# Two-layer graph attention kernel: shorter preparation phase, high/low feature split overlapped with the first chunk, and edge conversion issued one group ahead

A Trainium2 kernel in raw Bass, reviewed for correctness before it was run.

## The reference

~~~python
import numpy as np
import jax
import jax.numpy as jnp
def _softmax(x, axis=-1):
    return jax.nn.softmax(x, axis=axis)
def _gelu(x):
    return jax.nn.gelu(x, approximate=True)
def _silu(x):
    return jax.nn.silu(x)
def _sigmoid(x):
    return jax.nn.sigmoid(x)
def _layernorm(x, axis=-1, eps=1e-05):
    m = jnp.mean(x, axis=axis, keepdims=True)
    v = jnp.var(x, axis=axis, keepdims=True)
    return (x - m) / jnp.sqrt(v + eps)
def _scatter_add(tgt, idx, src, axis=0):
    return tgt.at[idx].add(src)
def _segment_sum(src, seg, n):
    return jax.ops.segment_sum(src, seg, n)
kernel_name = 'mk_adj_preln_d2_adj_r2_c60171'
def setup_inputs(seed: int=0):
    np.random.seed(seed)
    _w = jnp.asarray
    def _rec_inputs():
        import jax
        import jax.numpy as jnp
        _gk = jax.random.key(seed)
        x = -0.000929 + 1 * jax.random.normal(jax.random.fold_in(_gk, 1), (8192, 128), jnp.float32)
        _a = jax.random.bernoulli(jax.random.fold_in(_gk, 2), 0.000976562, (8192, 8192))
        adj = _a.astype(jnp.int32)
        return (x, adj)
    x, adj = _rec_inputs()
    def _L0_gnn_setup():
        import jax, jax.numpy as jnp
        import numpy as np
        NEG_INF = -9000000000000000.0
        ALPHA = 0.2
        key = jax.random.key(seed)
        k1, k2, k3, k4 = jax.random.split(key, 4)
        N, F_in, F_out = (4096, 128, 128)
        x = jax.random.normal(k1, (N, F_in), dtype=jnp.float32)
        adj = jax.random.randint(k2, (N, N), 0, 2, dtype=jnp.int32)
        W = jax.random.normal(k3, (F_in, F_out), dtype=jnp.float32) * (1.0 / np.sqrt(F_in))
        a = jax.random.normal(k4, (2 * F_out, 1), dtype=jnp.float32) * (1.0 / np.sqrt(2 * F_out))
        return {'x': x, 'adj': adj, 'W': W, 'a': a}
    _L0_gnn_all = _L0_gnn_setup()
    _L0_gnn_in = {k: v for k, v in _L0_gnn_all.items() if k in ('W', 'a')}
    del _L0_gnn_all
    def _L1_gnn_setup():
        import jax, jax.numpy as jnp
        import numpy as np
        ALPHA = 0.2
        NEG_BIG = -9000000000000000.0
        key = jax.random.key(seed)
        k1, k2, k3, k4 = jax.random.split(key, 4)
        N, F_IN, F_OUT = (4096, 128, 128)
        h = jax.random.normal(k1, (N, F_IN), dtype=jnp.float32)
        adj = jax.random.randint(k2, (N, N), 0, 2, dtype=jnp.int32)
        W = jax.random.normal(k3, (F_IN, F_OUT), dtype=jnp.float32) * (1.0 / np.sqrt(F_IN))
        a = jax.random.normal(k4, (2 * F_OUT, 1), dtype=jnp.float32) * (1.0 / np.sqrt(2 * F_OUT))
        return {'h': h, 'adj': adj, 'W': W, 'a': a}
    _L1_gnn_all = _L1_gnn_setup()
    _L1_gnn_in = {k: v for k, v in _L1_gnn_all.items() if k in ('W', 'a')}
    del _L1_gnn_all
    return {'x': x, 'adj': adj, 'L0_gnn_W': _L0_gnn_in['W'], 'L0_gnn_a': _L0_gnn_in['a'], 'L1_gnn_W': _L1_gnn_in['W'], 'L1_gnn_a': _L1_gnn_in['a']}
def reference(x, adj, L0_gnn_W, L0_gnn_a, L1_gnn_W, L1_gnn_a):
    import jax
    import jax.numpy as jnp
    def _L0_gnn_ref(x, adj, W, a):
        import jax, jax.numpy as jnp
        import numpy as np
        NEG_INF = -9000000000000000.0
        ALPHA = 0.2
        h = x @ W
        F_out = h.shape[1]
        a_src = a[:F_out, 0]
        a_dst = a[F_out:, 0]
        s_src = h @ a_src
        s_dst = h @ a_dst
        e = jax.nn.leaky_relu(s_src[:, None] + s_dst[None, :], negative_slope=ALPHA)
        e = jnp.where(adj > 0, e, jnp.float32(NEG_INF))
        attention = jax.nn.softmax(e, axis=1)
        h_prime = attention @ h
        return h_prime
    def _L1_gnn_ref(h, adj, W, a):
        import jax, jax.numpy as jnp
        import numpy as np
        ALPHA = 0.2
        NEG_BIG = -9000000000000000.0
        Wh = h @ W
        F_out = Wh.shape[1]
        a1 = a[:F_out, 0]
        a2 = a[F_out:, 0]
        e = (Wh @ a1)[:, None] + (Wh @ a2)[None, :]
        e = jnp.where(e >= 0, e, ALPHA * e)
        scores = jnp.where(adj > 0, e, NEG_BIG)
        attention = jax.nn.softmax(scores, axis=1)
        return attention @ Wh
    h = jnp.maximum(_layernorm(x, axis=-1), 0.0)
    x = x + _L0_gnn_ref(h, adj, L0_gnn_W, L0_gnn_a)
    h = jnp.maximum(_layernorm(x, axis=-1), 0.0)
    x = x + _L1_gnn_ref(h, adj, L1_gnn_W, L1_gnn_a)
    return x
_drawn_inputs = setup_inputs
def setup_inputs(seed=0):
    import zlib
    import numpy as np
    out = dict(_drawn_inputs(seed))
    spreads = {}
    factors = {}
    for name, (base, spread) in spreads.items():
        noise = np.random.default_rng([zlib.crc32(name.encode()), seed]).standard_normal(out[name].shape)
        drawn = base * np.exp(spread * noise) if base else spread * noise
        out[name] = jnp.asarray(drawn.astype(out[name].dtype))
    for name, factor in factors.items():
        out[name] = (out[name] * factor).astype(out[name].dtype)
    return out
~~~

## The kernel before

This version passed the check below.

~~~python
from contextlib import ExitStack
import concourse.bass as bass
from concourse import mybir
P = 128
ALU = mybir.AluOpType
ACT = mybir.ActivationFunctionType
F32 = mybir.dt.float32
F16 = mybir.dt.float16
BF16 = mybir.dt.bfloat16
I32 = mybir.dt.int32
AX_X = mybir.AxisListType.X
RMAX = bass.bass_isa.ReduceOp.max
RADD = bass.bass_isa.ReduceOp.add
SLOPE = 0.2
LN_EPS = 1e-5
STEEP = 2.0 ** 100
EXPONENT_BITS = 0x7F800000
ONE_SQUARED_BITS = float(0x7F000000)
LEAST_NORMAL_BITS = float(0x00800000)
FP16_ROOM = 2500.0
RING = 4
JG = 2
IB = 8
QUAD = 4
def gat2_kernel(nc, x, adj, W, WT, a, out):
    N, F = x.shape
    LAYERS = W.shape[0]
    T = N // P
    CHUNKS = T // IB
    CW = IB * P
    GROUPS = T // JG
    ROUNDS = GROUPS // RING
    QUADS = T // QUAD
    FD = F + 1
    DVE_STEPS = 14
    assert F == P and T % IB == 0 and GROUPS % RING == 0 and ROUNDS >= 3 and QUADS % 2 == 0
    x_tiles = x.rearrange("(t p) f -> p t f", p=P)
    out_tiles = out.rearrange("(t p) f -> p t f", p=P)
    with ExitStack() as ctx:
        def sb(name, shape, dt=F32):
            return ctx.enter_context(nc.sbuf_tensor(name, shape, dt))
        def sem(name):
            return ctx.enter_context(nc.semaphore(name))
        X = sb("X", [P, T, F])
        sbc = sb("sbc", [P, N])
        G = sb("G", [P, T, 4, FD], F16)
        adj_ring = sb("adj_ring", [P, RING, JG, CW], I32)
        rings = sb("rings", [P, T * F])
        h = rings[:, :].rearrange("p (t f) -> p t f", f=F)
        half = T * F // 2
        maskA = rings[:, 0:half].bitcast(BF16).rearrange("p (s q i) -> p s q i", s=RING, q=JG)
        maskB = rings[:, half:2 * half].bitcast(BF16).rearrange("p (s q i) -> p s q i", s=RING, q=JG)
        scratch = sb("scratch", [P, IB * FD + IB * F])
        comb = scratch[:, 0:IB * FD].rearrange("p (b f) -> p b f", f=FD)
        lone = scratch[:, IB * FD:].rearrange("p (b f) -> p b f", f=F)
        hn = [scratch[:, k * QUAD * F:(k + 1) * QUAD * F].rearrange("p (t f) -> p t f", f=F) for k in range(2)]
        hnT = [scratch[:, (2 + k) * QUAD * F:(3 + k) * QUAD * F] for k in range(2)]
        stats = scratch[:, 0:T * 6].rearrange("p (t s) -> p t s", s=6)
        moments = scratch[:, T * 6:T * 8].rearrange("p (t s) -> p t s", s=2)
        Wc = sb("Wc", [P, F])
        WTc = sb("WTc", [P, F])
        ac = sb("ac", [P, 2])
        rep = sb("rep", [P, F])
        Wsrc = sb("Wsrc", [P, F])
        Wa = sb("Wa", [P, 2])
        ident = sb("ident", [P, P])
        mean_h = sb("mean_h", [P, F])
        small = [sb(f"small{n}", [P, T]) for n in range(2)]
        rstd = sb("rstd", [P, T])
        shift = sb("shift", [P, T])
        sd = sb("sd", [P, T, 2])
        steep_d = sb("steep_d", [P, T])
        R = sb("R", [P, T])
        wA = sb("wA", [P, T])
        wB = sb("wB", [P, T])
        cA = sb("cA", [P, T], I32)
        icA = sb("icA", [P, T], I32)
        wAq = sb("wAq", [P, T])
        wBq = sb("wBq", [P, T])
        hsum = sb("hsum", [P, QUADS])
        col = sb("col", [P, 8])
        top_d, D, fro, fro_all, q0, hs = (col[:, n:n + 1] for n in range(6))
        q = sb("q", [P, 1], I32)
        no_nb = sb("no_nb", [P, IB])
        den_q = sb("den_q", [P, IB])
        inv = sb("inv", [P, IB])
        acc = ctx.enter_context(nc.psum_tensor("acc", [P, IB, 512], F32))
        w_landed = sem("w_landed")
        x_landed = sem("x_landed")
        adj_landed = [sem(f"adj_landed{k}") for k in range(RING)]
        stored = sem("stored")
        ident_made = sem("ident_made")
        dve_step = sem("dve_step")
        w_ready = sem("w_ready")
        wa_in_psum = sem("wa_in_psum")
        fro_ready = sem("fro_ready")
        fro_summed = sem("fro_summed")
        var_ready = sem("var_ready")
        sqrt_ready = sem("sqrt_ready")
        rstd_ready = sem("rstd_ready")
        hn_ready = sem("hn_ready")
        transposed = sem("transposed")
        hnT_ready = sem("hnT_ready")
        projected = sem("projected")
        quad_free = sem("quad_free")
        wa_ready = sem("wa_ready")
        stats_made = sem("stats_made")
        moments_made = sem("moments_made")
        top_ready = sem("top_ready")
        D_ready = sem("D_ready")
        exp_in = sem("exp_in")
        exp_ready = sem("exp_ready")
        hs_ready = sem("hs_ready")
        mean_in_psum = sem("mean_in_psum")
        scales_ready = sem("scales_ready")
        highA_ready = sem("highA_ready")
        highB_ready = sem("highB_ready")
        parts_ready = sem("parts_ready")
        relu_done = sem("relu_done")
        conv_done = sem("conv_done")
        a_made = sem("a_made")
        ab_ready = sem("ab_ready")
        ab_free = sem("ab_free")
        acc_ready = sem("acc_ready")
        bank_free = sem("bank_free")
        b_scaled = sem("b_scaled")
        comb_ready = sem("comb_ready")
        no_nb_ready = sem("no_nb_ready")
        den_ready = sem("den_ready")
        inv_ready = sem("inv_ready")
        o_ready = sem("o_ready")
        lone_ready = sem("lone_ready")
        lone_added = sem("lone_added")
        x_done = sem("x_done")
        def settle(eng, value):
            value = eng.snap(eng.to_reg(value))
            eng.wait_ge(x_landed, 16 * CHUNKS)
            return value
        block = ctx.enter_context(nc.Block())
        @block.sync
        def _(sp):
            for c in range(CHUNKS):
                sp.dma_start(X[:, c * IB:(c + 1) * IB, :], x_tiles[:, c * IB:(c + 1) * IB, :]).then_inc(x_landed, 16)
            def load_round(layer, r):
                for k in range(RING):
                    if layer is not None:
                        sp.wait_ge(conv_done, (layer * CHUNKS * ROUNDS + r - 1) * RING + k + 1)
                    sp.dma_start(adj_ring[:, k, :, :].rearrange("p q i -> p (q i)"),
                                 adj[bass.ds(r * RING + k, 1), :, :].rearrange("o p n -> (o p) n"))\
                      .then_inc(adj_landed[k], 16)
            def load_weights(layer):
                if layer is not None:
                    sp.wait_ge(parts_ready, layer * QUADS)
                l = 0 if layer is None else layer
                sp.dma_start(Wc[:, :], W[l, :, :]).then_inc(w_landed, 16)
                sp.dma_start(WTc[:, :], WT[l, :, :]).then_inc(w_landed, 16)
                sp.dma_start(ac[:, :], a[l, :, :]).then_inc(w_landed, 16)
            load_weights(None)
            load_round(None, 0)
            with sp.Fori(1, CHUNKS * ROUNDS) as r:
                load_round(0, r)
            for layer in range(1, LAYERS):
                load_weights(layer)
                with sp.Fori(0, CHUNKS * ROUNDS) as r:
                    load_round(layer, r)
            with sp.Fori(0, CHUNKS) as c:
                sp.wait_ge(x_done, c + ((LAYERS - 1) * CHUNKS + 2))
                sp.dma_start(out_tiles[:, bass.ds(c * IB, IB), :], X[:, bass.ds(c * IB, IB), :]).then_inc(stored, 16)
            sp.wait_ge(stored, 16 * CHUNKS)
        @block.gpsimd
        def _(pool):
            nc.gpsimd.memset(ident[:, :], 0.0).then_inc(ident_made, 1)
            pool.wait_ge(ident_made, 1)
            nc.gpsimd.affine_select(out=ident[:, :], in_=ident[:, :], compare_op=ALU.not_equal, fill=1.0,
                                    base=0, pattern=[[-1, P]], channel_multiplier=1).then_inc(ident_made, 1)
            pool.sem_inc(x_done, 1)
            with pool.Fori(0, LAYERS) as l:
                pool.wait_ge(fro_ready, settle(pool, l + 1))
                nc.gpsimd.partition_all_reduce(fro_all, fro, P, RADD).then_inc(fro_summed, 1)
                pool.wait_ge(top_ready, settle(pool, l + 1))
                nc.gpsimd.partition_all_reduce(D, top_d, P, RMAX).then_inc(D_ready, 1)
                pool.wait_ge(scales_ready, settle(pool, l + 1))
                with pool.Fori(0, QUADS) as n:
                    t0 = n * QUAD
                    nc.gpsimd.tensor_tensor(G[:, bass.ds(t0, QUAD), 2, 0:F], h[:, bass.ds(t0, QUAD), :],
                                            wBq[:, bass.ds(t0, QUAD)].unsqueeze(2).to_broadcast([P, QUAD, F]),
                                            ALU.mult).then_inc(highB_ready, 1)
                with pool.Fori(0, CHUNKS) as c:
                    n = l * CHUNKS + c
                    rows = X[:, bass.ds(c * IB, IB), :]
                    pool.wait_ge(inv_ready, n + 1)
                    nc.gpsimd.tensor_tensor(lone, no_nb[:, :].unsqueeze(2).to_broadcast([P, IB, F]),
                                            mean_h[:, :].unsqueeze(1).to_broadcast([P, IB, F]),
                                            ALU.mult).then_inc(lone_ready, 1)
                    pool.wait_ge(lone_ready, settle(pool, n + 1))
                    nc.gpsimd.tensor_tensor(rows, rows, lone, ALU.add).then_inc(lone_added, 1)
                    pool.wait_ge(lone_added, settle(pool, n + 1))
                    pool.wait_ge(o_ready, n + 1)
                    nc.gpsimd.tensor_tensor(rows, rows, comb[:, :, 0:F], ALU.add).then_inc(x_done, 1)
        @block.scalar
        def _(act):
            def prepare(l):
                act.wait_ge(w_ready, l + 1)
                nc.scalar.activation(rep_junk, Wc[:, :], ACT.Square, accum_out=fro).then_inc(fro_ready, 1)
                act.wait_ge(var_ready, l + 1)
                nc.scalar.activation(small[1][:, :], small[0][:, :], ACT.Sqrt)
                nc.scalar.activation(q0, q0, ACT.Sqrt).then_inc(sqrt_ready, 1)
                act.wait_ge(rstd_ready, settle(act, l + 1))
                with act.Fori(0, QUADS // 2) as m:
                    for k in range(2):
                        n = l * QUADS + m * 2 + k
                        t0 = (m * 2 + k) * QUAD
                        for i in range(QUAD):
                            ins = nc.scalar.activation(hn[k][:, i, :], X[:, bass.ds(t0 + i, 1), :].rearrange("p o f -> p (o f)"),
                                                       ACT.Relu, bias=shift[:, bass.ds(t0 + i, 1)],
                                                       scale=rstd[:, bass.ds(t0 + i, 1)])
                        ins.then_inc(hn_ready, 1)
                        act.wait_ge(transposed, settle(act, n + 1))
                        act.wait_ge(quad_free, n + 1)
                        nc.scalar.activation(hnT[k], acc[:, k, :], ACT.Copy,
                                             accum_out=hsum[:, bass.ds(m * 2 + k, 1)]).then_inc(hnT_ready, 1)
                act.wait_ge(exp_in, l + 1)
                nc.scalar.activation(wA[:, :], small[0][:, :], ACT.Exp)
                nc.scalar.activation(wB[:, :], small[0][:, :], ACT.Exp, scale=SLOPE)
                nc.scalar.activation(R[:, :], small[1][:, :], ACT.Exp).then_inc(exp_ready, 1)
                act.wait_ge(scales_ready, settle(act, l + 1))
                with act.Fori(0, QUADS) as m:
                    for i in range(QUAD):
                        t = m * QUAD + i
                        ins = nc.scalar.activation(G[:, bass.ds(t, 1), 0, 0:F].rearrange("p o f -> p (o f)"),
                                                   h[:, bass.ds(t, 1), :].rearrange("p o f -> p (o f)"),
                                                   ACT.Copy, scale=wAq[:, bass.ds(t, 1)])
                    ins.then_inc(highA_ready, 1)
                act.wait_ge(parts_ready, (l + 1) * QUADS)
            def group(l, c, r, k):
                n = ((l * CHUNKS + c) * ROUNDS + r) * RING + k
                act.wait_ge(ab_free, settle(act, n + 1))
                for j in range(JG):
                    ins = nc.scalar.activation(maskA[:, k, j, :], sbc[:, bass.ds(c * CW, CW)], ACT.Relu,
                                               bias=steep_d[:, bass.ds((r * RING + k) * JG + j, 1)])
                ins.then_inc(relu_done, 1)
            def evacuate(l, c):
                n = l * CHUNKS + c
                act.wait_ge(x_done, n + 1)
                for b in range(IB):
                    if b < IB - 1:
                        act.wait_ge(acc_ready, settle(act, n * (IB - 1) + b + 1))
                    else:
                        act.wait_ge(ab_free, settle(act, (n + 1) * GROUPS + RING))
                    nc.scalar.activation(comb[:, b, :], acc[:, b, FD:2 * FD], ACT.Copy,
                                         scale=R[:, bass.ds(c * IB + b, 1)]).then_inc(b_scaled, 1)
            def normalise(l, c):
                n = l * CHUNKS + c
                act.wait_ge(inv_ready, n + 1)
                for b in range(IB):
                    ins = nc.scalar.activation(comb[:, b, 0:F], comb[:, b, 0:F], ACT.Copy, scale=inv[:, b:b + 1])
                ins.then_inc(o_ready, 1)
            def chunk(l, c, first):
                for k in range(RING):
                    group(l, c, 0, k)
                    if k == 1 and not first:
                        evacuate(l, c - 1)
                if not first:
                    normalise(l, c - 1)
                with act.Fori(1, ROUNDS) as r:
                    for k in range(RING):
                        group(l, c, r, k)
            rep_junk = mean_h[:, :]
            with act.Fori(0, LAYERS) as l:
                prepare(l)
                chunk(l, 0, True)
                with act.Fori(1, CHUNKS) as c:
                    chunk(l, c, False)
                evacuate(l, CHUNKS - 1)
                normalise(l, CHUNKS - 1)
        @block.tensor
        def _(pe):
            def prepare(l):
                pe.wait_ge(w_ready, l + 1)
                nc.tensor.matmul(acc[:, 5, 0:2], WTc[:, :], ac[:, :], start=True, stop=True)
                nc.tensor.matmul(acc[:, 5, F:2 * F], WTc[:, :], rep[:, :], start=True, stop=True)\
                  .then_inc(wa_in_psum, 1)
                pe.wait_ge(wa_ready, settle(pe, l + 1))
                with pe.Fori(0, QUADS // 2) as m:
                    for k in range(2):
                        n = l * QUADS + m * 2 + k
                        pe.wait_ge(hn_ready, n + 1)
                        for i in range(QUAD):
                            ins = nc.tensor.transpose(acc[:, k, i * P:(i + 1) * P], hn[k][:, i, :], ident[:, :])
                        ins.then_inc(transposed, 1)
                        pe.wait_ge(hnT_ready, n + 1)
                        pe.wait_ge(quad_free, n + 1)
                        for i in range(QUAD):
                            nc.tensor.matmul(acc[:, 2 + k, i * F:(i + 1) * F], hnT[k][:, i * P:(i + 1) * P], Wc[:, :],
                                             start=True, stop=True)
                            nc.tensor.matmul(acc[:, 6 + k, 2 * i:2 * i + 2], hnT[k][:, i * P:(i + 1) * P],
                                             Wa[:, :], start=True, stop=True)
                        nc.tensor.matmul(acc[:, 4 + k, :], Wsrc[:, :], hnT[k], start=True, stop=True)\
                          .then_inc(projected, 1)
                pe.wait_ge(hs_ready, l + 1)
                nc.tensor.matmul(acc[:, 7, 0:F], rep[:, :], Wc[:, :], start=True, stop=True).then_inc(mean_in_psum, 1)
                pe.wait_ge(parts_ready, settle(pe, (l + 1) * QUADS))
            def group(l, c, r, k, first=False, last=False):
                n = ((l * CHUNKS + c) * ROUNDS + r) * RING + k
                pe.wait_ge(ab_ready, n + 1)
                for b in range(IB):
                    if first:
                        pe.wait_ge(bank_free, (l * CHUNKS + c) * IB + b + 1)
                    for j in range(JG):
                        t = (r * RING + k) * JG + j
                        for side, mask in enumerate((maskA, maskB)):
                            for part in range(2):
                                ins = nc.tensor.matmul(acc[:, b, side * FD:(side + 1) * FD], mask[:, k, j, b * P:(b + 1) * P],
                                                       G[:, bass.ds(t, 1), 2 * side + part, :].rearrange("p o f -> p (o f)"),
                                                       start=first and j == 0 and side == 0 and part == 0,
                                                       stop=last and j == JG - 1 and part == 1, skip_group_check=True)
                    if last and b < IB - 1:
                        ins.then_inc(acc_ready, 1)
                ins.then_inc(ab_free, 1)
            def chunk(l, c):
                for k in range(RING):
                    group(l, c, 0, k, first=k == 0)
                with pe.Fori(1, ROUNDS - 1) as r:
                    for k in range(RING):
                        group(l, c, r, k)
                for k in range(RING):
                    group(l, c, ROUNDS - 1, k, last=k == RING - 1)
            pe.wait_ge(ident_made, 2)
            pe.sem_inc(ab_free, RING)
            pe.sem_inc(bank_free, IB)
            with pe.Fori(0, LAYERS) as l:
                prepare(l)
                with pe.Fori(0, CHUNKS) as c:
                    chunk(l, c)
        @block.vector
        def _(dve):
            qf = q[:, :].bitcast(F32)
            s_col, d_col = sd[:, :, 0], sd[:, :, 1]
            def prepare(l):
                links = [0]
                def link(ins):
                    links[0] += 1
                    ins.then_inc(dve_step, 1)
                    dve.wait_ge(dve_step, l * DVE_STEPS + links[0])
                dve.wait_ge(x_done, l * CHUNKS + 1)
                dve.wait_ge(x_landed, 16 * CHUNKS)
                dve.wait_ge(w_landed, (l + 1) * 48)
                nc.vector.tensor_copy(rep[:, :], ac[:, 0:1].to_broadcast([P, F])).then_inc(w_ready, 1)
                with dve.Fori(0, T // 8) as m:
                    for i in range(8):
                        t = m * 8 + i
                        ins = nc.vector.bn_stats(stats[:, bass.ds(t, 1), :].rearrange("p o s -> p (o s)"),
                                                 X[:, bass.ds(t, 1), :].rearrange("p o f -> p (o f)"))
                    ins.then_inc(stats_made, 1)
                dve.wait_ge(stats_made, settle(dve, (l + 1) * (T // 8)))
                for t in range(T):
                    ins = nc.vector.bn_aggr(moments[:, t, :], stats[:, t, :])
                ins.then_inc(moments_made, 1)
                dve.wait_ge(moments_made, l + 1)
                nc.vector.tensor_scalar(small[0][:, :], moments[:, :, 1], LN_EPS, None, ALU.add)
                dve.wait_ge(fro_summed, l + 1)
                nc.vector.tensor_scalar(q0, fro_all, 1e-30, None, ALU.max).then_inc(var_ready, 1)
                dve.wait_ge(wa_in_psum, l + 1)
                nc.vector.tensor_copy(Wa[:, :], acc[:, 5, 0:2])
                nc.vector.tensor_copy(Wsrc[:, :], acc[:, 5, F:2 * F]).then_inc(wa_ready, 1)
                dve.wait_ge(sqrt_ready, l + 1)
                link(nc.vector.reciprocal(rstd[:, :], small[1][:, :]))
                link(nc.vector.tensor_tensor(small[1][:, :], rstd[:, :], rstd[:, :], ALU.mult))
                link(nc.vector.tensor_tensor(small[1][:, :], small[1][:, :], small[0][:, :], ALU.mult))
                link(nc.vector.tensor_scalar(small[1][:, :], small[1][:, :], -0.5, 1.5, ALU.mult, ALU.add))
                link(nc.vector.tensor_tensor(rstd[:, :], rstd[:, :], small[1][:, :], ALU.mult))
                nc.vector.scalar_tensor_tensor(shift[:, :], moments[:, :, 0], -1.0, rstd[:, :],
                                               ALU.mult, ALU.mult).then_inc(rstd_ready, 1)
                link(nc.vector.reciprocal(q0, q0))
                link(nc.vector.tensor_scalar(q0, q0, FP16_ROOM, None, ALU.mult))
                nc.vector.tensor_scalar(q[:, :], q0.bitcast(I32), EXPONENT_BITS, None, ALU.bitwise_and)
                with dve.Fori(0, QUADS // 2) as m:
                    for k in range(2):
                        t0 = (m * 2 + k) * QUAD
                        dve.wait_ge(projected, l * QUADS + m * 2 + k + 1)
                        nc.vector.tensor_copy(h[:, bass.ds(t0, QUAD), :].rearrange("p t f -> p (t f)"), acc[:, 2 + k, :])
                        nc.vector.tensor_copy(sd[:, bass.ds(t0, QUAD), :].rearrange("p t f -> p (t f)"),
                                              acc[:, 6 + k, 0:2 * QUAD])
                        nc.vector.tensor_scalar(sbc[:, bass.ds(t0 * P, QUAD * P)], acc[:, 4 + k, :], STEEP, None,
                                                ALU.mult).then_inc(quad_free, 1)
                dve.wait_ge(quad_free, (l + 1) * QUADS + 2)
                nc.vector.tensor_reduce(top_d, d_col, AX_X, ALU.max).then_inc(top_ready, 1)
                link(nc.vector.tensor_reduce(hs, hsum[:, :], AX_X, ALU.add))
                nc.vector.tensor_scalar(rep[:, :], hs.to_broadcast([P, F]), 1.0 / N, None, ALU.mult).then_inc(hs_ready, 1)
                nc.vector.tensor_scalar(steep_d[:, :], d_col, STEEP, None, ALU.mult)
                dve.wait_ge(D_ready, l + 1)
                nc.vector.tensor_scalar(small[0][:, :], d_col, D, None, ALU.subtract)
                link(nc.vector.tensor_scalar(small[1][:, :], s_col, D, SLOPE - 1.0, ALU.add, ALU.mult))
                nc.vector.tensor_scalar(small[1][:, :], small[1][:, :], 0.0, None, ALU.min).then_inc(exp_in, 1)
                dve.wait_ge(exp_ready, l + 1)
                link(nc.vector.tensor_scalar(cA[:, :], wA[:, :].bitcast(I32), EXPONENT_BITS, None, ALU.bitwise_and))
                link(nc.vector.tensor_scalar(cA[:, :], cA[:, :], LEAST_NORMAL_BITS, None, ALU.max))
                link(nc.vector.tensor_scalar(icA[:, :], cA[:, :], -1.0, ONE_SQUARED_BITS, ALU.mult, ALU.add))
                link(nc.vector.tensor_tensor(wA[:, :], wA[:, :], icA[:, :].bitcast(F32), ALU.mult))
                nc.vector.tensor_scalar(wAq[:, :], wA[:, :], qf, None, ALU.mult)
                nc.vector.tensor_scalar(wBq[:, :], wB[:, :], qf, None, ALU.mult).then_inc(scales_ready, 1)
                nc.vector.tensor_copy(G[:, :, 0, F], wA[:, :])
                link(nc.vector.tensor_copy(G[:, :, 2, F], wB[:, :]))
                nc.vector.tensor_tensor(G[:, :, 1, F], wA[:, :], G[:, :, 0, F], ALU.subtract)
                nc.vector.tensor_tensor(G[:, :, 3, F], wB[:, :], G[:, :, 2, F], ALU.subtract)
                dve.wait_ge(mean_in_psum, l + 1)
                nc.vector.tensor_copy(mean_h[:, :], acc[:, 7, 0:F])
                with dve.Fori(0, QUADS) as m:
                    dve.wait_ge(highA_ready, l * QUADS + m + 1)
                    dve.wait_ge(highB_ready, l * QUADS + m + 1)
                    for i in range(QUAD):
                        t = m * QUAD + i
                        for side, w in enumerate((wAq, wBq)):
                            high, low = (G[:, bass.ds(t, 1), 2 * side + part, 0:F].rearrange("p o f -> p (o f)")
                                         for part in range(2))
                            ins = nc.vector.scalar_tensor_tensor(low, h[:, bass.ds(t, 1), :].rearrange("p o f -> p (o f)"),
                                                                 w[:, bass.ds(t, 1)], high, ALU.mult, ALU.subtract)
                    ins.then_inc(parts_ready, 1)
                dve.wait_ge(parts_ready, settle(dve, (l + 1) * QUADS))
                assert links[0] == DVE_STEPS, links[0]
            def group(l, c, r, k):
                done = ((l * CHUNKS + c) * ROUNDS + r)
                n = done * RING + k
                dve.wait_ge(adj_landed[k], done * 16 + 16)
                dve.wait_ge(ab_free, n + 1)
                for j in range(JG):
                    ins = nc.vector.tensor_scalar(maskB[:, k, j, :], adj_ring[:, k, j, :], 0.0,
                                                  cA[:, bass.ds((r * RING + k) * JG + j, 1)].bitcast(F32),
                                                  ALU.is_gt, ALU.mult)
                ins.then_inc(conv_done, 1)
                dve.wait_ge(relu_done, n + 1)
                dve.wait_ge(conv_done, n + 1)
                nc.vector.tensor_tensor(maskA[:, k, :, :], maskA[:, k, :, :], maskB[:, k, :, :], ALU.min).then_inc(a_made, 1)
                dve.wait_ge(a_made, n + 1)
                nc.vector.tensor_tensor(maskB[:, k, :, :], maskA[:, k, :, :], maskB[:, k, :, :], ALU.is_lt)\
                  .then_inc(ab_ready, 1)
            def evacuate(l, c):
                n = l * CHUNKS + c
                for b in range(IB):
                    dve.wait_ge(b_scaled, n * IB + b + 1)
                    nc.vector.tensor_tensor(comb[:, b, :], comb[:, b, :], acc[:, b, 0:FD], ALU.add).then_inc(bank_free, 1)
                dve.wait_ge(bank_free, (n + 2) * IB)
                nc.vector.tensor_scalar(no_nb[:, :], comb[:, :, F], 0.0, None, ALU.is_equal).then_inc(no_nb_ready, 1)
                dve.wait_ge(no_nb_ready, n + 1)
                nc.vector.scalar_tensor_tensor(den_q[:, :], comb[:, :, F], qf, no_nb[:, :], ALU.mult, ALU.add)\
                  .then_inc(den_ready, 1)
                dve.wait_ge(den_ready, n + 1)
                nc.vector.reciprocal(inv[:, :], den_q[:, :]).then_inc(inv_ready, 1)
            def chunk(l, c, first):
                for k in range(RING):
                    group(l, c, 0, k)
                    if k == 1 and not first:
                        evacuate(l, c - 1)
                with dve.Fori(1, ROUNDS) as r:
                    for k in range(RING):
                        group(l, c, r, k)
            dve.sem_inc(quad_free, 2)
            with dve.Fori(0, LAYERS) as l:
                prepare(l)
                chunk(l, 0, True)
                with dve.Fori(1, CHUNKS) as c:
                    chunk(l, c, False)
                evacuate(l, CHUNKS - 1)
    return nc
def kernel(x, adj, L0_gnn_W, L0_gnn_a, L1_gnn_W, L1_gnn_a):
    import numpy as np
    import concourse.bacc as bacc
    from concourse.bass_utils import run_bass_kernel_spmd
    x, adj = np.asarray(x), np.asarray(adj)
    N, F = x.shape
    CW = IB * P
    W = np.stack([np.asarray(L0_gnn_W), np.asarray(L1_gnn_W)])
    a = np.stack([np.asarray(L0_gnn_a), np.asarray(L1_gnn_a)])
    blocks = adj.reshape(N // CW, CW, N // (JG * P), JG, P).transpose(0, 2, 4, 3, 1)
    arrays = {
        "x": np.ascontiguousarray(x),
        "adj": np.ascontiguousarray(blocks).reshape(-1, P, JG * CW),
        "W": np.ascontiguousarray(W),
        "WT": np.ascontiguousarray(W.transpose(0, 2, 1)),
        "a": np.ascontiguousarray(a.reshape(2, 2, F).transpose(0, 2, 1)),
    }
    nc = bacc.Bacc("TRN2", target_bir_lowering=False, num_devices=1)
    args = [nc.dram_tensor(n, v.shape, mybir.dt.from_np(v.dtype), kind="ExternalInput").ap() for n, v in arrays.items()]
    out = nc.dram_tensor("out", x.shape, F32, kind="ExternalOutput").ap()
    gat2_kernel(nc, *args, out)
    r = run_bass_kernel_spmd(nc, [arrays], core_ids=[0])
    return r.results[0]["out"]
~~~

## The change

The change removes serial time around the attention loop. Each input chunk of X lands on its own semaphore, so the statistics start early, and the transposes and projections are software-pipelined over two buffers on ScalarE and TensorE. The fp16 high/low split of the features is made in octets, ordered so that each mask slot's two octets of `h` are released together. This lets the first round of chunk 0 start while the rest of the split is still being made. VectorE also converts the adjacency of the next group between the two dependent mask operations of the current one, with `cA` extended by `JG` columns for the wrap into the next chunk.

~~~diff
--- before.py
+++ after.py
@@ -31,10 +31,11 @@
     GROUPS = T // JG
     ROUNDS = GROUPS // RING
     QUADS = T // QUAD
     FD = F + 1
+    OCTETS = [o for k in range(RING) for o in (k, RING + k)]
     DVE_STEPS = 14
-    assert F == P and T % IB == 0 and GROUPS % RING == 0 and ROUNDS >= 3 and QUADS % 2 == 0
+    assert F == P and T == 2 * RING * IB and GROUPS % RING == 0 and ROUNDS >= 3 and QUADS % 2 == 0
     x_tiles = x.rearrange("(t p) f -> p t f", p=P)
     out_tiles = out.rearrange("(t p) f -> p t f", p=P)
     with ExitStack() as ctx:
         def sb(name, shape, dt=F32):
@@ -72,9 +73,9 @@
         steep_d = sb("steep_d", [P, T])
         R = sb("R", [P, T])
         wA = sb("wA", [P, T])
         wB = sb("wB", [P, T])
-        cA = sb("cA", [P, T], I32)
+        cA = sb("cA", [P, T + JG], I32)
         icA = sb("icA", [P, T], I32)
         wAq = sb("wAq", [P, T])
         wBq = sb("wBq", [P, T])
         hsum = sb("hsum", [P, QUADS])
@@ -85,9 +86,9 @@
         den_q = sb("den_q", [P, IB])
         inv = sb("inv", [P, IB])
         acc = ctx.enter_context(nc.psum_tensor("acc", [P, IB, 512], F32))
         w_landed = sem("w_landed")
-        x_landed = sem("x_landed")
+        x_landed = [sem(f"x_landed{c}") for c in range(CHUNKS)]
         adj_landed = [sem(f"adj_landed{k}") for k in range(RING)]
         stored = sem("stored")
         ident_made = sem("ident_made")
         dve_step = sem("dve_step")
@@ -133,15 +134,13 @@
         lone_added = sem("lone_added")
         x_done = sem("x_done")
         def settle(eng, value):
             value = eng.snap(eng.to_reg(value))
-            eng.wait_ge(x_landed, 16 * CHUNKS)
+            eng.wait_ge(x_landed[0], 16)
             return value
         block = ctx.enter_context(nc.Block())
         @block.sync
         def _(sp):
-            for c in range(CHUNKS):
-                sp.dma_start(X[:, c * IB:(c + 1) * IB, :], x_tiles[:, c * IB:(c + 1) * IB, :]).then_inc(x_landed, 16)
             def load_round(layer, r):
                 for k in range(RING):
                     if layer is not None:
                         sp.wait_ge(conv_done, (layer * CHUNKS * ROUNDS + r - 1) * RING + k + 1)
@@ -149,14 +148,16 @@
                                  adj[bass.ds(r * RING + k, 1), :, :].rearrange("o p n -> (o p) n"))\
                       .then_inc(adj_landed[k], 16)
             def load_weights(layer):
                 if layer is not None:
-                    sp.wait_ge(parts_ready, layer * QUADS)
+                    sp.wait_ge(parts_ready, layer * CHUNKS)
                 l = 0 if layer is None else layer
                 sp.dma_start(Wc[:, :], W[l, :, :]).then_inc(w_landed, 16)
                 sp.dma_start(WTc[:, :], WT[l, :, :]).then_inc(w_landed, 16)
                 sp.dma_start(ac[:, :], a[l, :, :]).then_inc(w_landed, 16)
             load_weights(None)
+            for c in range(CHUNKS):
+                sp.dma_start(X[:, c * IB:(c + 1) * IB, :], x_tiles[:, c * IB:(c + 1) * IB, :]).then_inc(x_landed[c], 16)
             load_round(None, 0)
             with sp.Fori(1, CHUNKS * ROUNDS) as r:
                 load_round(0, r)
             for layer in range(1, LAYERS):
@@ -179,12 +180,12 @@
                 nc.gpsimd.partition_all_reduce(fro_all, fro, P, RADD).then_inc(fro_summed, 1)
                 pool.wait_ge(top_ready, settle(pool, l + 1))
                 nc.gpsimd.partition_all_reduce(D, top_d, P, RMAX).then_inc(D_ready, 1)
                 pool.wait_ge(scales_ready, settle(pool, l + 1))
-                with pool.Fori(0, QUADS) as n:
-                    t0 = n * QUAD
-                    nc.gpsimd.tensor_tensor(G[:, bass.ds(t0, QUAD), 2, 0:F], h[:, bass.ds(t0, QUAD), :],
-                                            wBq[:, bass.ds(t0, QUAD)].unsqueeze(2).to_broadcast([P, QUAD, F]),
+                for o in OCTETS:
+                    t0 = o * IB
+                    nc.gpsimd.tensor_tensor(G[:, t0:t0 + IB, 2, 0:F], h[:, t0:t0 + IB, :],
+                                            wBq[:, t0:t0 + IB].unsqueeze(2).to_broadcast([P, IB, F]),
                                             ALU.mult).then_inc(highB_ready, 1)
                 with pool.Fori(0, CHUNKS) as c:
                     n = l * CHUNKS + c
                     rows = X[:, bass.ds(c * IB, IB), :]
@@ -205,36 +206,45 @@
                 act.wait_ge(var_ready, l + 1)
                 nc.scalar.activation(small[1][:, :], small[0][:, :], ACT.Sqrt)
                 nc.scalar.activation(q0, q0, ACT.Sqrt).then_inc(sqrt_ready, 1)
                 act.wait_ge(rstd_ready, settle(act, l + 1))
-                with act.Fori(0, QUADS // 2) as m:
-                    for k in range(2):
-                        n = l * QUADS + m * 2 + k
-                        t0 = (m * 2 + k) * QUAD
-                        for i in range(QUAD):
-                            ins = nc.scalar.activation(hn[k][:, i, :], X[:, bass.ds(t0 + i, 1), :].rearrange("p o f -> p (o f)"),
-                                                       ACT.Relu, bias=shift[:, bass.ds(t0 + i, 1)],
-                                                       scale=rstd[:, bass.ds(t0 + i, 1)])
-                        ins.then_inc(hn_ready, 1)
-                        act.wait_ge(transposed, settle(act, n + 1))
-                        act.wait_ge(quad_free, n + 1)
-                        nc.scalar.activation(hnT[k], acc[:, k, :], ACT.Copy,
-                                             accum_out=hsum[:, bass.ds(m * 2 + k, 1)]).then_inc(hnT_ready, 1)
+                def normalised(m, k):
+                    t0 = (m * 2 + k) * QUAD
+                    for i in range(QUAD):
+                        ins = nc.scalar.activation(hn[k][:, i, :], X[:, bass.ds(t0 + i, 1), :].rearrange("p o f -> p (o f)"),
+                                                   ACT.Relu, bias=shift[:, bass.ds(t0 + i, 1)],
+                                                   scale=rstd[:, bass.ds(t0 + i, 1)])
+                    ins.then_inc(hn_ready, 1)
+                def from_psum(m, k):
+                    n = l * QUADS + m * 2 + k
+                    act.wait_ge(transposed, settle(act, n + 1))
+                    act.wait_ge(quad_free, n + 1)
+                    nc.scalar.activation(hnT[k], acc[:, k, :], ACT.Copy,
+                                         accum_out=hsum[:, bass.ds(m * 2 + k, 1)]).then_inc(hnT_ready, 1)
+                normalised(0, 0)
+                with act.Fori(0, QUADS // 2 - 1) as m:
+                    normalised(m, 1)
+                    from_psum(m, 0)
+                    normalised(m + 1, 0)
+                    from_psum(m, 1)
+                normalised(QUADS // 2 - 1, 1)
+                from_psum(QUADS // 2 - 1, 0)
+                from_psum(QUADS // 2 - 1, 1)
                 act.wait_ge(exp_in, l + 1)
                 nc.scalar.activation(wA[:, :], small[0][:, :], ACT.Exp)
                 nc.scalar.activation(wB[:, :], small[0][:, :], ACT.Exp, scale=SLOPE)
                 nc.scalar.activation(R[:, :], small[1][:, :], ACT.Exp).then_inc(exp_ready, 1)
-                act.wait_ge(scales_ready, settle(act, l + 1))
-                with act.Fori(0, QUADS) as m:
-                    for i in range(QUAD):
-                        t = m * QUAD + i
-                        ins = nc.scalar.activation(G[:, bass.ds(t, 1), 0, 0:F].rearrange("p o f -> p (o f)"),
-                                                   h[:, bass.ds(t, 1), :].rearrange("p o f -> p (o f)"),
-                                                   ACT.Copy, scale=wAq[:, bass.ds(t, 1)])
-                    ins.then_inc(highA_ready, 1)
-                act.wait_ge(parts_ready, (l + 1) * QUADS)
-            def group(l, c, r, k):
+                act.wait_ge(scales_ready, l + 1)
+                for o in OCTETS[0:4]:
+                    high(o)
+            def high(o):
+                for t in range(o * IB, (o + 1) * IB):
+                    ins = nc.scalar.activation(G[:, t, 0, 0:F], h[:, t, :], ACT.Copy, scale=wAq[:, t:t + 1])
+                ins.then_inc(highA_ready, 1)
+            def group(l, c, r, k, fresh=False):
                 n = ((l * CHUNKS + c) * ROUNDS + r) * RING + k
+                if fresh:
+                    act.wait_ge(parts_ready, l * CHUNKS + 2 * k + 2)
                 act.wait_ge(ab_free, settle(act, n + 1))
                 for j in range(JG):
                     ins = nc.scalar.activation(maskA[:, k, j, :], sbc[:, bass.ds(c * CW, CW)], ACT.Relu,
                                                bias=steep_d[:, bass.ds((r * RING + k) * JG + j, 1)])
@@ -256,9 +266,12 @@
                     ins = nc.scalar.activation(comb[:, b, 0:F], comb[:, b, 0:F], ACT.Copy, scale=inv[:, b:b + 1])
                 ins.then_inc(o_ready, 1)
             def chunk(l, c, first):
                 for k in range(RING):
-                    group(l, c, 0, k)
+                    group(l, c, 0, k, fresh=first)
+                    if first and 2 * k + 4 < CHUNKS:
+                        high(OCTETS[2 * k + 4])
+                        high(OCTETS[2 * k + 5])
                     if k == 1 and not first:
                         evacuate(l, c - 1)
                 if not first:
                     normalise(l, c - 1)
@@ -280,27 +293,35 @@
                 nc.tensor.matmul(acc[:, 5, 0:2], WTc[:, :], ac[:, :], start=True, stop=True)
                 nc.tensor.matmul(acc[:, 5, F:2 * F], WTc[:, :], rep[:, :], start=True, stop=True)\
                   .then_inc(wa_in_psum, 1)
                 pe.wait_ge(wa_ready, settle(pe, l + 1))
-                with pe.Fori(0, QUADS // 2) as m:
-                    for k in range(2):
-                        n = l * QUADS + m * 2 + k
-                        pe.wait_ge(hn_ready, n + 1)
-                        for i in range(QUAD):
-                            ins = nc.tensor.transpose(acc[:, k, i * P:(i + 1) * P], hn[k][:, i, :], ident[:, :])
-                        ins.then_inc(transposed, 1)
-                        pe.wait_ge(hnT_ready, n + 1)
-                        pe.wait_ge(quad_free, n + 1)
-                        for i in range(QUAD):
-                            nc.tensor.matmul(acc[:, 2 + k, i * F:(i + 1) * F], hnT[k][:, i * P:(i + 1) * P], Wc[:, :],
-                                             start=True, stop=True)
-                            nc.tensor.matmul(acc[:, 6 + k, 2 * i:2 * i + 2], hnT[k][:, i * P:(i + 1) * P],
-                                             Wa[:, :], start=True, stop=True)
-                        nc.tensor.matmul(acc[:, 4 + k, :], Wsrc[:, :], hnT[k], start=True, stop=True)\
-                          .then_inc(projected, 1)
+                def transposes(m, k):
+                    pe.wait_ge(hn_ready, l * QUADS + m * 2 + k + 1)
+                    for i in range(QUAD):
+                        ins = nc.tensor.transpose(acc[:, k, i * P:(i + 1) * P], hn[k][:, i, :], ident[:, :])
+                    ins.then_inc(transposed, 1)
+                def projections(m, k):
+                    n = l * QUADS + m * 2 + k
+                    pe.wait_ge(hnT_ready, n + 1)
+                    pe.wait_ge(quad_free, n + 1)
+                    for i in range(QUAD):
+                        nc.tensor.matmul(acc[:, 2 + k, i * F:(i + 1) * F], hnT[k][:, i * P:(i + 1) * P], Wc[:, :],
+                                         start=True, stop=True)
+                        nc.tensor.matmul(acc[:, 6 + k, 2 * i:2 * i + 2], hnT[k][:, i * P:(i + 1) * P],
+                                         Wa[:, :], start=True, stop=True)
+                    nc.tensor.matmul(acc[:, 4 + k, :], Wsrc[:, :], hnT[k], start=True, stop=True)\
+                      .then_inc(projected, 1)
+                transposes(0, 0)
+                with pe.Fori(0, QUADS // 2 - 1) as m:
+                    transposes(m, 1)
+                    projections(m, 0)
+                    transposes(m + 1, 0)
+                    projections(m, 1)
+                transposes(QUADS // 2 - 1, 1)
+                projections(QUADS // 2 - 1, 0)
+                projections(QUADS // 2 - 1, 1)
                 pe.wait_ge(hs_ready, l + 1)
                 nc.tensor.matmul(acc[:, 7, 0:F], rep[:, :], Wc[:, :], start=True, stop=True).then_inc(mean_in_psum, 1)
-                pe.wait_ge(parts_ready, settle(pe, (l + 1) * QUADS))
             def group(l, c, r, k, first=False, last=False):
                 n = ((l * CHUNKS + c) * ROUNDS + r) * RING + k
                 pe.wait_ge(ab_ready, n + 1)
                 for b in range(IB):
@@ -342,18 +363,16 @@
                     links[0] += 1
                     ins.then_inc(dve_step, 1)
                     dve.wait_ge(dve_step, l * DVE_STEPS + links[0])
                 dve.wait_ge(x_done, l * CHUNKS + 1)
-                dve.wait_ge(x_landed, 16 * CHUNKS)
                 dve.wait_ge(w_landed, (l + 1) * 48)
                 nc.vector.tensor_copy(rep[:, :], ac[:, 0:1].to_broadcast([P, F])).then_inc(w_ready, 1)
-                with dve.Fori(0, T // 8) as m:
-                    for i in range(8):
-                        t = m * 8 + i
-                        ins = nc.vector.bn_stats(stats[:, bass.ds(t, 1), :].rearrange("p o s -> p (o s)"),
-                                                 X[:, bass.ds(t, 1), :].rearrange("p o f -> p (o f)"))
-                    ins.then_inc(stats_made, 1)
-                dve.wait_ge(stats_made, settle(dve, (l + 1) * (T // 8)))
+                for c in range(CHUNKS):
+                    dve.wait_ge(x_landed[c], 16)
+                    for t in range(c * IB, (c + 1) * IB):
+                        ins = nc.vector.bn_stats(stats[:, t, :], X[:, t, :])
+                ins.then_inc(stats_made, 1)
+                dve.wait_ge(stats_made, settle(dve, l + 1))
                 for t in range(T):
                     ins = nc.vector.bn_aggr(moments[:, t, :], stats[:, t, :])
                 ins.then_inc(moments_made, 1)
                 dve.wait_ge(moments_made, l + 1)
@@ -392,11 +411,12 @@
                 nc.vector.tensor_scalar(small[0][:, :], d_col, D, None, ALU.subtract)
                 link(nc.vector.tensor_scalar(small[1][:, :], s_col, D, SLOPE - 1.0, ALU.add, ALU.mult))
                 nc.vector.tensor_scalar(small[1][:, :], small[1][:, :], 0.0, None, ALU.min).then_inc(exp_in, 1)
                 dve.wait_ge(exp_ready, l + 1)
-                link(nc.vector.tensor_scalar(cA[:, :], wA[:, :].bitcast(I32), EXPONENT_BITS, None, ALU.bitwise_and))
-                link(nc.vector.tensor_scalar(cA[:, :], cA[:, :], LEAST_NORMAL_BITS, None, ALU.max))
-                link(nc.vector.tensor_scalar(icA[:, :], cA[:, :], -1.0, ONE_SQUARED_BITS, ALU.mult, ALU.add))
+                link(nc.vector.tensor_scalar(cA[:, 0:T], wA[:, :].bitcast(I32), EXPONENT_BITS, None, ALU.bitwise_and))
+                link(nc.vector.tensor_scalar(cA[:, 0:T], cA[:, 0:T], LEAST_NORMAL_BITS, None, ALU.max))
+                nc.vector.tensor_copy(cA[:, T:T + JG], cA[:, 0:JG])
+                link(nc.vector.tensor_scalar(icA[:, :], cA[:, 0:T], -1.0, ONE_SQUARED_BITS, ALU.mult, ALU.add))
                 link(nc.vector.tensor_tensor(wA[:, :], wA[:, :], icA[:, :].bitcast(F32), ALU.mult))
                 nc.vector.tensor_scalar(wAq[:, :], wA[:, :], qf, None, ALU.mult)
                 nc.vector.tensor_scalar(wBq[:, :], wB[:, :], qf, None, ALU.mult).then_inc(scales_ready, 1)
                 nc.vector.tensor_copy(G[:, :, 0, F], wA[:, :])
@@ -404,34 +424,35 @@
                 nc.vector.tensor_tensor(G[:, :, 1, F], wA[:, :], G[:, :, 0, F], ALU.subtract)
                 nc.vector.tensor_tensor(G[:, :, 3, F], wB[:, :], G[:, :, 2, F], ALU.subtract)
                 dve.wait_ge(mean_in_psum, l + 1)
                 nc.vector.tensor_copy(mean_h[:, :], acc[:, 7, 0:F])
-                with dve.Fori(0, QUADS) as m:
-                    dve.wait_ge(highA_ready, l * QUADS + m + 1)
-                    dve.wait_ge(highB_ready, l * QUADS + m + 1)
-                    for i in range(QUAD):
-                        t = m * QUAD + i
-                        for side, w in enumerate((wAq, wBq)):
-                            high, low = (G[:, bass.ds(t, 1), 2 * side + part, 0:F].rearrange("p o f -> p (o f)")
-                                         for part in range(2))
-                            ins = nc.vector.scalar_tensor_tensor(low, h[:, bass.ds(t, 1), :].rearrange("p o f -> p (o f)"),
-                                                                 w[:, bass.ds(t, 1)], high, ALU.mult, ALU.subtract)
-                    ins.then_inc(parts_ready, 1)
-                dve.wait_ge(parts_ready, settle(dve, (l + 1) * QUADS))
                 assert links[0] == DVE_STEPS, links[0]
-            def group(l, c, r, k):
-                done = ((l * CHUNKS + c) * ROUNDS + r)
-                n = done * RING + k
+            def low(l, o):
+                for high_ready in (highA_ready, highB_ready):
+                    dve.wait_ge(high_ready, l * CHUNKS + OCTETS.index(o) + 1)
+                for t in range(o * IB, (o + 1) * IB):
+                    for side, w in enumerate((wAq, wBq)):
+                        ins = nc.vector.scalar_tensor_tensor(G[:, t, 2 * side + 1, 0:F], h[:, t, :], w[:, t:t + 1],
+                                                             G[:, t, 2 * side, 0:F], ALU.mult, ALU.subtract)
+                ins.then_inc(parts_ready, 1)
+            def edges(l, c, r, k):
+                if k == RING:
+                    r, k = r + 1, 0
+                done = (l * CHUNKS + c) * ROUNDS + r
                 dve.wait_ge(adj_landed[k], done * 16 + 16)
-                dve.wait_ge(ab_free, n + 1)
+                dve.wait_ge(ab_free, done * RING + k + 1)
                 for j in range(JG):
                     ins = nc.vector.tensor_scalar(maskB[:, k, j, :], adj_ring[:, k, j, :], 0.0,
                                                   cA[:, bass.ds((r * RING + k) * JG + j, 1)].bitcast(F32),
                                                   ALU.is_gt, ALU.mult)
                 ins.then_inc(conv_done, 1)
+            def group(l, c, r, k, more=True):
+                n = ((l * CHUNKS + c) * ROUNDS + r) * RING + k
                 dve.wait_ge(relu_done, n + 1)
                 dve.wait_ge(conv_done, n + 1)
                 nc.vector.tensor_tensor(maskA[:, k, :, :], maskA[:, k, :, :], maskB[:, k, :, :], ALU.min).then_inc(a_made, 1)
+                if more:
+                    edges(l, c, r, k + 1)
                 dve.wait_ge(a_made, n + 1)
                 nc.vector.tensor_tensor(maskB[:, k, :, :], maskA[:, k, :, :], maskB[:, k, :, :], ALU.is_lt)\
                   .then_inc(ab_ready, 1)
             def evacuate(l, c):
@@ -445,22 +466,32 @@
                 nc.vector.scalar_tensor_tensor(den_q[:, :], comb[:, :, F], qf, no_nb[:, :], ALU.mult, ALU.add)\
                   .then_inc(den_ready, 1)
                 dve.wait_ge(den_ready, n + 1)
                 nc.vector.reciprocal(inv[:, :], den_q[:, :]).then_inc(inv_ready, 1)
-            def chunk(l, c, first):
+            def chunk(l, c, first=False, last=False):
                 for k in range(RING):
                     group(l, c, 0, k)
+                    if first and k + 2 < RING:
+                        low(l, OCTETS[2 * k + 4])
+                        low(l, OCTETS[2 * k + 5])
                     if k == 1 and not first:
                         evacuate(l, c - 1)
-                with dve.Fori(1, ROUNDS) as r:
+                with dve.Fori(1, ROUNDS - last) as r:
                     for k in range(RING):
                         group(l, c, r, k)
+                if last:
+                    for k in range(RING):
+                        group(l, c, ROUNDS - 1, k, more=k < RING - 1)
             dve.sem_inc(quad_free, 2)
             with dve.Fori(0, LAYERS) as l:
                 prepare(l)
-                chunk(l, 0, True)
-                with dve.Fori(1, CHUNKS) as c:
-                    chunk(l, c, False)
+                for o in OCTETS[0:4]:
+                    low(l, o)
+                edges(l, 0, 0, 0)
+                chunk(l, 0, first=True)
+                with dve.Fori(1, CHUNKS - 1) as c:
+                    chunk(l, c)
+                chunk(l, CHUNKS - 1, last=True)
                 evacuate(l, CHUNKS - 1)
     return nc
 def kernel(x, adj, L0_gnn_W, L0_gnn_a, L1_gnn_W, L1_gnn_a):
     import numpy as np
~~~

## The check

The check is the build for the chip, then a run in the instruction-level simulator with its race detector on. The run must end, and the outputs must be finite and agree with the reference within bounds. The ways it can end:

A. it passes
B. a data race: two accesses to the same memory (SBUF, PSUM or DRAM) that nothing orders, a PSUM bank conflict among them
C. a semaphore race: a wait that different increments can meet, or an increment or clear that is not ordered with a wait and can change what the wait sees
D. deadlock or hang: instructions wait on each other for ever, whether the build finds the cycle, the simulator stops, or the run times out
E. NaN or inf turns up in an output or on the way
F. wrong values: finite, but they differ from the reference by more than the check allows
G. a read of memory that was never written or still holds another tile's data, or an access out of bounds
H. the build refuses the kernel: no space, an operand or instruction that the hardware rules do not allow, or a check of the builder such as low-precision accumulation
I. the chip stops the program with an error

## The review, before the run

The sizes are T=64, CHUNKS=8, GROUPS=32, ROUNDS=8, RING=4, JG=2, QUADS=16 and LAYERS=2. OCTETS = [0,4,1,5,2,6,3,7].

**Masks over `h` (highest risk).** One mask slot is 2·1024 bf16, which is 1024 floats or 8 tiles. So `maskA[k]` covers octet k and `maskB[k]` covers octet 4+k.
- ScalarE writes `maskA[k]` only after `act.wait_ge(parts_ready, l * CHUNKS + 2 * k + 2)`. At that count octets k and 4+k are both split. `low` has itself waited on `highA_ready` and `highB_ready`, so the ScalarE and GpSimd reads are ordered too.
- VectorE writes `maskB[0]` in `edges(l, 0, 0, 0)` after `low` on 0,4,1,5. It writes slot 1 (octet 5) in group 0, slot 2 (octet 6) in group 1 after `low` on 2,6, and slot 3 (octet 7) in group 2 after `low` on 3,7. Readers on other engines are covered.
- VectorE's own reads in `low` are not covered for slots 0, 2 and 3. The old `dve.wait_ge(parts_ready, ...)` is gone, and only program order separates read from overwrite. This is a write after a read on one in-order queue. The Trainium skill's VectorE page (DVE Perf Modes) measures stale data only for a read after a write. This is the place that deserves the least trust.

**G against TensorE.** The `parts_ready` wait on TensorE was removed. Round r reads octet r. Octet 0 is split before the first `ab_ready`, and all eight are split before group 2 of round 0. `ab_ready` comes from VectorE after those writes and after its waits on the highs, so the order is transitive. The `mean_h` copy out of bank 7 also precedes it.

**Deadlock in round 0.** ScalarE runs highs 0–3, group 0, highs 4–5, group 1, highs 6–7, group 2, group 3. VectorE runs lows 0–3, edges 0, group 0, lows 4–5, group 1, lows 6–7, and so on. Group 2 on ScalarE needs six parts, which follow VectorE's group 0. Group 3 needs eight, which follow group 1. No cycle.

**Look-ahead.** `edges` for group n+1 needs `ab_free` ≥ n+2, meaning groups through n−3 are finished with the initial 4. Those already have `ab_ready`. Before `evacuate`, edges reach only k=2, which needs no group of the new chunk, so `bank_free` closes no cycle. `conv_done` gets 1+255=256 per layer, matching SP's `(layer * CHUNKS * ROUNDS + r - 1) * RING + k + 1`. The wrapped index reaches 65, and `cA` has 66 columns. The copied values are multiples of 2^23 with few significant bits, so they are exact in fp32. The following `link` orders the copy before its readers. There are still 14 links.

**Preparation pipeline.** `hn_ready`, `transposed`, `hnT_ready` and `projected` still advance in quad order.
- `hn[0]` is rewritten by `normalised(m + 1, 0)` after `from_psum(m, 0)` waited on `transposed`; `hn[1]` likewise.
- Bank k is rewritten by a transpose only after `projections` waited on that bank's `hnT_ready`.
- `hnT[k]` and banks 2+k, 4+k, 6+k are guarded by `quad_free` ≥ n+1, which means quad q−2 is drained.
- ScalarE issues quad q+1's normalise before waiting on quad q, so TensorE's earlier transpose cannot starve.

**Loads.** VectorE waits on every `x_landed[c]`; other readers of X follow through `rstd_ready` or `inv_ready`. The change of `settle` to `x_landed[0]` is satisfiable early. The second layer's weights wait for eight parts, after the last use of `Wc`.

**Layer change.** `w_ready` follows `x_done` ≥ 9 and the last `evacuate`, so scratch, `rings`, G and PSUM are free. `bank_free` stands at 72 and `ab_free` at 260, as needed.

**Space.** By hand count the tensors take about 212,220 of about 212,800 bytes per partition. `cA` adds only 8, and the semaphores number about 60.

**Numerics.** The arithmetic and order of accumulation are unchanged. `start` still occurs once per bank and chunk. No unwritten byte is read.

The `scales_ready` wait on ScalarE lost its `settle`, but neighbouring waits such as `exp_in` never had one.

Chances: A 74, B 13, C 2, D 4, E 1, F 2, G 1, H 2, I 1.

Forecast: A

## The result

The version failed with a data race.

~~~text
RaceCondition: Single-core race (core 0)
WRITE(rings) without proper synchronization with prior op READ(rings) which is DVE instruction #227, but this WRITE is only synchronized with DVE instructions through #206.
Prior Instruction I-2560 : DVE TensorScalarPtr out=[dt.float16@G_set+16899:[[33024, 128], [1, 128]]] in=[dt.float32@rings_set+4096:[[8192, 128], [1, 128]], dt.float32@wBq_set+32:[[64, 128], [1, 1]], dt.float16@G_set+16770:[[33024, 128], [1, 128]]] op0=AluOpType.mult reverse0=False op1=AluOpType.subtract reverse1=False apply_transpose=False is_tensor_scalar_addr=False is_scalar_tensor_tensor=True is_tensor_tensor_scan=False negate_second_output=False 
Current Instruction I-2627 : DVE TensorScalarPtr wait:S[ab_free]>=R[DVE_tmp_2624] out=[dt.bfloat16@rings_set+8192:[[16384, 128], [1, 1024]]] in=[dt.int32@adj_ring_set:[[8192, 128], [1, 1024]], 0, dt.float32@cA_set:[[66, 128], [1, 1]]] op0=AluOpType.is_gt reverse0=False op1=AluOpType.mult reverse1=False apply_transpose=False is_tensor_scalar_addr=False is_scalar_tensor_tensor=False is_tensor_tensor_scan=False negate_second_output=False 
~~~

## The repair

A later version passed the same check. Against the failing version:

~~~diff
--- before.py
+++ after.py
@@ -434,7 +434,9 @@
                         ins = nc.vector.scalar_tensor_tensor(G[:, t, 2 * side + 1, 0:F], h[:, t, :], w[:, t:t + 1],
                                                              G[:, t, 2 * side, 0:F], ALU.mult, ALU.subtract)
                 ins.then_inc(parts_ready, 1)
-            def edges(l, c, r, k):
+            def edges(l, c, r, k, fresh=False):
+                if fresh and k < RING:
+                    dve.wait_ge(parts_ready, l * CHUNKS + 2 * k + 2)
                 if k == RING:
                     r, k = r + 1, 0
                 done = (l * CHUNKS + c) * ROUNDS + r
@@ -445,13 +447,13 @@
                                                   cA[:, bass.ds((r * RING + k) * JG + j, 1)].bitcast(F32),
                                                   ALU.is_gt, ALU.mult)
                 ins.then_inc(conv_done, 1)
-            def group(l, c, r, k, more=True):
+            def group(l, c, r, k, fresh=False, more=True):
                 n = ((l * CHUNKS + c) * ROUNDS + r) * RING + k
                 dve.wait_ge(relu_done, n + 1)
                 dve.wait_ge(conv_done, n + 1)
                 nc.vector.tensor_tensor(maskA[:, k, :, :], maskA[:, k, :, :], maskB[:, k, :, :], ALU.min).then_inc(a_made, 1)
                 if more:
-                    edges(l, c, r, k + 1)
+                    edges(l, c, r, k + 1, fresh)
                 dve.wait_ge(a_made, n + 1)
                 nc.vector.tensor_tensor(maskB[:, k, :, :], maskA[:, k, :, :], maskB[:, k, :, :], ALU.is_lt)\
                   .then_inc(ab_ready, 1)
@@ -469,7 +471,7 @@
                 nc.vector.reciprocal(inv[:, :], den_q[:, :]).then_inc(inv_ready, 1)
             def chunk(l, c, first=False, last=False):
                 for k in range(RING):
-                    group(l, c, 0, k)
+                    group(l, c, 0, k, fresh=first)
                     if first and k + 2 < RING:
                         low(l, OCTETS[2 * k + 4])
                         low(l, OCTETS[2 * k + 5])
@@ -486,7 +488,7 @@
                 prepare(l)
                 for o in OCTETS[0:4]:
                     low(l, o)
-                edges(l, 0, 0, 0)
+                edges(l, 0, 0, 0, fresh=True)
                 chunk(l, 0, first=True)
                 with dve.Fori(1, CHUNKS - 1) as c:
                     chunk(l, c)
~~~

## Which parts matter

Each of these was run through the same check:

- only the part of the repair at lines 437 to 437 (from `def edges(l, c, r, k):`) of the failing version: failed with a data race, as before
- only the part of the repair at lines 448 to 448 (from `def group(l, c, r, k, more=True):`) of the failing version: failed with a data race, as before
- the repair without its part at lines 454 to 454 (from `edges(l, c, r, k + 1)`) of the failing version: failed with a data race, as before
- the repair without its part at lines 472 to 472 (from `group(l, c, 0, k)`) of the failing version: failed with a data race, as before
- the repair without its part at lines 489 to 489 (from `edges(l, 0, 0, 0)`) of the failing version: failed with a data race, as before

## Why

**The lines.** `rings` holds three things: `h`, `maskA` and `maskB`. `low` reads `h[:, t, :]` on VectorE. `edges` then writes `maskB[:, k, j, :]` over the same bytes on VectorE, and for the pair that the tool named no semaphore wait joins the two. The old version had `dve.wait_ge(parts_ready, settle(dve, (l + 1) * QUADS))` at the end of `prepare`. The change deleted it. The waits on `parts_ready` that remain are on ScalarE and before the weight loads.

**Decoding the message.**
- The write is at `rings_set+8192` in bf16 units, 1024 long. That is floats 4096 to 4607: slot 0 of `maskB`, j = 0, tiles 32 to 35 of `h`. The operand `cA` at offset 0 makes it `edges(l, 0, 0, 0)`.
- The read is at `rings_set+4096` in floats, 128 long, with `wBq_set+32`. It is tile 32, the first tile of octet 4, in `low`. The output G+16899 is 32·516 + 3·129, so it is the low part of side B.

**Counting VectorE instructions in the first layer trip.**
- The second bulk copy, `link(nc.vector.tensor_copy(G[:, :, 2, F], wB[:, :]))`, is #206. It carries the fourteenth link, so its wait covers #206.
- Two subtractions and the `mean_h` copy are #207 to #209, and octet 0 is #210 to #225. Tile 32 is then #226 for side A and #227 for side B.

These numbers equal the tool's 227 and 206.

No later wait before the write reaches past #206. `highA_ready` and `highB_ready` follow `scales_ready` (#204), and `mean_in_psum` follows `hs_ready` (#193). `adj_landed[0]` follows a load that waits on nothing. `ab_free` ≥ 1 is met by TensorE's opening `sem_inc`.

**The repair.** The cure is `dve.wait_ge(parts_ready, l * CHUNKS + 2 * k + 2)` inside `edges`. The value 2k+2 means that octets k and 4+k have been split. The last `low` instruction of each octet carries the increment, so every read of slot k's bytes by `low` is then complete. This is a real ordering of write after read, not a change that hides the access.

The remaining lines carry `fresh` to that wait.
- Leaving out the change at `edges(l, 0, 0, 0)` still fails, because slot 0 is then unguarded.
- Leaving out the change at `edges(l, c, r, k + 1)`, or the one at `group(l, c, 0, k)`, also still fails. Slot 0 is guarded there, so a later slot races too.
- By counting, those are slots 2 and 3. `conv_done` ≥ 2 and ≥ 3, waited on in groups 1 and 2, are raised before the lows of octets 2, 6 and 3, 7. `relu_done` reaches only parts 4 and 6.
- Slot 1 is already covered by `conv_done` ≥ 1, which comes after the first four lows. Its new wait looks redundant (not run).
- The part at line 437 alone and the part at line 448 alone both fail, since neither hands `fresh=True` to any call.

**What has nothing to do with it.** The separate `x_landed` semaphores, the software-pipelined transposes and the wider `cA` are untouched by the repair, and the repaired version passes with them.

**Not settled.** The runs of parts do not show which pair each of them reported. Nor is it shown why #227 was named and not another read of tiles 32 to 35.

## On a chip

Harm on a chip is not shown and looks unlikely: the Trainium skill's PSUM page calls the VectorE queue strict FIFO, and by the count above the named read lies 47 instructions before the write (#227 against #274). By the same count the nearest unguarded pairs, in slots 2 and 3, are three instructions apart. The measured stale results between VectorE instructions are reads after writes; no page measures a write after a read between two VectorE instructions, so this rests on inference and no chip run is shown.

## The review in hindsight

The review found the exact place. It wrote "VectorE's own reads in `low` are not covered for slots 0, 2 and 3" and noted that the old wait was gone. The later sentence "This is a write after a read on one in-order queue." is true. The step that went wrong is the forecast drawn from it, which supposed that the race detector accepts program order on one engine for that kind of pair.

The skill page it leaned on speaks about what silicon was measured to do, while the check includes a race detector. That page's silence about writes after reads between two instructions was taken as permission.

The code offered a clue. ScalarE and TensorE each had their own `parts_ready` wait, so the deleted VectorE wait on VectorE's own semaphore had an effect that those did not give: ordering VectorE's reads of `h` before VectorE's writes of `maskB`. The dense `link` and `conv_done` waits show the same habit of not leaving dependent VectorE instructions to queue order. Having counted three uncovered slots, the review should have forecast B and not given it 13.

## What to carry to other kernels

When a change deletes a wait that an engine makes on its own semaphore, list the pairs only that wait ordered, writes over earlier reads included. The race detector here reported a same-engine write after read even with dozens of instructions between the two. Where buffers share bytes, check for every writer, the reading engine included, that the waits before it cover all earlier readers of those bytes. Do this for each slot, because guarding only the first slot still failed.
